# A change to a kernel

A Trainium2 kernel in raw Bass. Each change is traced through the code before it is run; then its result is given, and at the end why.

## The inputs

The reference program's inputs, by name, type and shape:

~~~text
x: float32 [16, 256, 128]
ctx_1024: float32 [16, 64, 128]
L0_attn_gamma: float32 [128]
L0_attn_w_q: float32 [128, 1024]
L0_attn_w_kv: float32 [128, 2048]
L0_attn_null_kv: float32 [16, 4, 64]
L0_attn_q_scale: float32 [64]
L0_attn_k_scale: float32 [64]
L0_attn_w_out: float32 [1024, 128]
L0_xattn_wq: float32 [16, 8, 8]
L0_xattn_bq: float32 [16, 8]
L0_xattn_wk: float32 [16, 8, 8]
L0_xattn_bk: float32 [16, 8]
L0_xattn_wv: float32 [16, 8, 8]
L0_xattn_bv: float32 [16, 8]
L0_xattn_wo: float32 [128, 128]
L0_xattn_bo: float32 [128]
L0_ffn_W1: float32 [8, 512, 128]
L0_ffn_b1: float32 [8, 512]
L0_ffn_W2: float32 [8, 128, 512]
L0_ffn_b2: float32 [8, 128]
~~~

## The kernel

This version passes the check below. Parts that the changes do not touch are left out, as marked.

~~~python
import math
from contextlib import ExitStack
import numpy as np
import concourse.bass as bass
from concourse import mybir
F32 = mybir.dt.float32
F32R = mybir.dt.float32r
ALU = mybir.AluOpType
ACT = mybir.ActivationFunctionType
AX = mybir.AxisListType
P = 128
NB, SEQ = 16, 256
NT = SEQ // P
H, DH = 16, 64
HP = H // 2
HD = H * DH
NULLS = 2
NN = H * NULLS
CTX = 64
XH, XD = 16, 8
GROUPS = 8
INTER = 512
OC = INTER // P
EPS = 1e-5
ATTN_SCALE = 8.0
SEED_SCALE = 65536.0
MASKED = 1e30
QK_CHUNKS = 8
V_CHUNKS = 8
QK_DVE, QK_ACT = (0, 1, 3, 5), (2, 4, 6, 7)
V_DVE, V_ACT = (2,), (0, 1, 3, 4, 5, 6, 7)
PC = 12
TILE_PC = (4, 8)
XC = 4
def slopes():
    start = 2.0 ** (-2.0 ** (-(math.log2(H) - 3.0)))
    return np.array([start * start ** i for i in range(H)], dtype=np.float32)
class Steps:
    def __init__(self, sem):
        self.sem, self.n, self.offset = sem, 0, 0
    def mark(self, ins):
        ins.then_inc(self.sem, 1)
        self.n += 1
    def value(self):
        return self.n + self.offset
    def wait(self, eng):
        eng.wait_ge(self.sem, self.value())
    def enter_loop(self, i, per_turn):
        self.offset, self.before, self.per_turn = i * per_turn, self.n, per_turn
    def leave_loop(self, turns):
        assert self.n - self.before == self.per_turn, ("steps of a turn", self.n - self.before)
        self.n, self.offset = self.before + turns * self.per_turn, 0
def chunks_to(chunks, n, c):
    return len(chunks) * n + sum(k <= c for k in chunks)
def score_heads(t, c):
    n = 4 if t == 0 else 2
    return [2 * (n * (c // 2) + j) + c % 2 for j in range(n)]
def need(eng, sem, value):
    if not (isinstance(value, int) and value <= 0):
        eng.wait_ge(sem, value)
def program(nc, x, ctxT, gamma, w_q, w_kv, wqT, wvT, wout, nk, nvT, q_scale, k_scale,
            xwq, xwk, xwv, xbq, xbk, xbv, xwoT, xbo, w1b, w2T, b2, ident_in, dist_in, nullbias_in,
            hmask_in, out):
    with ExitStack() as ctx:
        def sb(name, shape, dt=F32):
            return ctx.enter_context(nc.sbuf_tensor(name, shape, dt))
        def sem(name):
            return ctx.enter_context(nc.semaphore(name))
        psS = [ctx.enter_context(nc.psum_tensor(f"psS{k}", [P, 512], F32)) for k in range(2)]
        psT = [ctx.enter_context(nc.psum_tensor(f"psT{k}", [P, 512], F32)) for k in range(2)]
        psJ = [ctx.enter_context(nc.psum_tensor(f"psJ{k}", [P, 512], F32)) for k in range(2)]
        psY = [ctx.enter_context(nc.psum_tensor(f"psY{k}", [P, 512], F32)) for k in range(2)]
        ident = sb("ident", [P, P])
        dist = sb("dist", [P, SEQ])
        alibi = sb("alibi", [P, H, SEQ])
        nullbias = sb("nullbias", [P, NT, NN])
        hmask = sb("hmask", [P, XH])
        gam = sb("gam", [P, 1])
        qks2 = sb("qks2", [P, 2])
# ... lines 80 to 86 left out
        null_v = sb("null_v", [NN, P])
        nkrow = sb("nkrow", [NN, 2 * DH])
# ... lines 89 to 91 left out
        nkT = sb("nkT", [P, NN])
# ... lines 93 to 150 left out
        LN = ("ln1", "ln2", "ln3", "ln4")
# ... lines 152 to 158 left out
        wqk_raw = pr[1][:, 0:8, :].rearrange("p h k -> p (h k)")
        wvT_s, wout_s = (pr[1][:, 8 + 4 * k:12 + 4 * k, :].rearrange("p h k -> p (h k)")
                         .rearrange("p (c d) -> p c d", c=HP) for k in range(2))
        wqT_s = pr[0][:, 0:8, :]
        nvT_s = pr[0][:, 8:10, :].rearrange("p h k -> p (h k)").rearrange("p (c n) -> p c n", c=HP)
        ctxT_s = xp[0][:].rearrange("p h k -> p (h k)")
        w_loaded = sem("w_loaded")
        c_loaded = sem("c_loaded")
        n_loaded = sem("n_loaded")
        h_loaded = sem("h_loaded")
        a_loaded = sem("a_loaded")
        g_loaded = sem("g_loaded")
        xin_loaded = sem("xin_loaded")
        xres_loaded = sem("xres_loaded")
        ffn_loaded = sem("ffn_loaded")
        stored = sem("stored")
        nkT_ready = sem("nkT_ready")
        wn_ready = sem("wn_ready")
        m_ready = sem("m_ready")
# ... lines 178 to 205 left out
        wn_split = sem("wn_split")
        m_split = sem("m_split")
        nullv_copied = sem("nullv_copied")
        alibi_ready = sem("alibi_ready")
        xn_ready = sem("xn_ready")
        xnT_split = sem("xnT_split")
        ssq_ready = sem("ssq_ready")
# ... lines 213 to 227 left out
        h2_added = sem("h2_added")
        x3_ready = sem("x3_ready")
        var_ready = {n: sem(f"{n}_var_ready") for n in LN}
        act_step = sem("act_step")
        nkseed_ready = sem("nkseed_ready")
        nkT_copied = sem("nkT_copied")
        kvx_copied = sem("kvx_copied")
# ... lines 235 to 264 left out
        FIRST = 2
        TURNS = (NB - 2 - FIRST) // 2
        def schedule(eng, iteration, steps=None, per_turn=0):
            for i in range(FIRST):
                iteration(i, i % 2 == 1, (i - 1) // 2)
# ... lines 270 to 278 left out
        def stages(i):
            if isinstance(i, int):
                return i + 2 < NB, i + 1 < NB, i >= 1, i >= 2
            return True, True, True, True
        block = ctx.enter_context(nc.Block())
        @block.sync
        def _(sp):
            sp.dma_start(xin[:], x_dram[:, 0]).then_inc(xin_loaded, 16)
            sp.dma_start(ident[:], ident_in).then_inc(c_loaded, 16)
            sp.dma_start(wqk_raw[:, 0:HD], w_q).then_inc(w_loaded, 16)
            sp.dma_start(gam[:], gamma).then_inc(c_loaded, 16)
            sp.dma_start(wqk_raw[:, HD:2 * HD], w_kv[:, 0:HD]).then_inc(w_loaded, 16)
            sp.dma_start(nkrow[:, 0:DH], nk).then_inc(n_loaded, 16)
            sp.dma_start(nksc[:, 0:DH], q_scale.rearrange("d a -> a d").broadcast_to([NN, DH])).then_inc(n_loaded, 16)
            sp.dma_start(nksc[:, DH:2 * DH], k_scale.rearrange("d a -> a d").broadcast_to([NN, DH])).then_inc(n_loaded, 16)
            sp.dma_start(wqT_s, wqT).then_inc(h_loaded, 16)
            for half in range(2):
                sp.dma_start(qks2[half * DH:(half + 1) * DH, 0:1], q_scale).then_inc(c_loaded, 16)
                sp.dma_start(qks2[half * DH:(half + 1) * DH, 1:2], k_scale).then_inc(c_loaded, 16)
            sp.dma_start(wvT_s, wvT).then_inc(h_loaded, 16)
            sp.dma_start(wout_s, wout).then_inc(h_loaded, 16)
            sp.dma_start(nvT_s, nvT).then_inc(h_loaded, 16)
            sp.dma_start(dist[:], dist_in).then_inc(a_loaded, 16)
            sp.dma_start(nullbias[:], nullbias_in).then_inc(a_loaded, 16)
            sp.dma_start(xres[:], x_dram[:, 0]).then_inc(xres_loaded, 16)
            sp.dma_start(ctxT_s, ctxT).then_inc(g_loaded, 16)
            sp.dma_start(hmask[:], hmask_in).then_inc(g_loaded, 16)
            for k, (w, b) in enumerate(((xwq, xbq), (xwk, xbk), (xwv, xbv))):
                sp.dma_start(xw[:, k, :], w).then_inc(g_loaded, 16)
                sp.dma_start(xb[:, k:k + 1], b).then_inc(g_loaded, 16)
            sp.dma_start(xwo[:], xwoT).then_inc(g_loaded, 16)
            sp.dma_start(bo[:], xbo.broadcast_to([P, P])).then_inc(g_loaded, 16)
            def ffn_load(g):
                sp.dma_start(w1s[:], w1_dram[:, g]).then_inc(ffn_loaded, 16)
                sp.dma_start(w2s[:], w2_dram[:, g]).then_inc(ffn_loaded, 16)
                sp.dma_start(b2s[:], b2[g]).then_inc(ffn_loaded, 16)
            ffn_load(0)
            def iteration(i, w, g):
                d, a, c, e = stages(i)
                if d:
                    sp.wait_ge(xn_ready, i + 2)
                    sp.dma_start(xin[:], x_dram[:, i + 2]).then_inc(xin_loaded, 16)
                if e:
                    sp.wait_ge(x3_ready, i - 1)
                    sp.dma_start(out_dram[:, i - 2], x3[:]).then_inc(stored, 16)
                if w and not (isinstance(g, int) and g + 1 >= GROUPS):
                    sp.wait_ge(w12raw_ready, g + 1)
                    sp.wait_ge(w12raw_copied, 2 * g + 2)
                    ffn_load(g + 1)
                if a:
                    sp.wait_ge(y_added, NT * (i + 1))
                    sp.dma_start(xres[:], x_dram[:, i + 1]).then_inc(xres_loaded, 16)
            sp.wait_ge(xn_ready, 1)
            sp.dma_start(xin[:], x_dram[:, 1]).then_inc(xin_loaded, 16)
            schedule(sp, iteration)
            sp.wait_ge(x3_ready, NB - 1)
            sp.dma_start(out_dram[:, NB - 2], x3[:]).then_inc(stored, 16)
            sp.wait_ge(x3_ready, NB)
            sp.dma_start(out_dram[:, NB - 1], x3[:]).then_inc(stored, 16)
            sp.wait_ge(stored, 16 * NB)
        @block.tensor
        def _(pe):
            read = {}
            def take(bank, read_by, value):
                if bank in read:
                    need(pe, *read[bank])
                read[bank] = (read_by, value)
            def split_product(dst, hi, lo, whi, wlo):
                pe.matmul(dst, hi, whi, start=True, stop=False)
                pe.matmul(dst, hi, wlo, start=False, stop=False)
                return pe.matmul(dst, lo, whi, start=False, stop=True)
            def turn_null_keys():
                pe.wait_ge(nkrow_ready, 1)
                take('J0', nkT_copied, 1)
                pe.transpose(psJ[0][:, 0:NN], nkrow[:], ident[0:NN, 0:NN]).then_inc(nkT_ready, 1)
            def merged_nulls():
                pe.wait_ge(nkT_copied, 1)
                pe.wait_ge(h_loaded, 16 * 4)
                take('J0', wn_split, 1)
                take('J1', wn_split, 1)
                for h in list(range(0, H, 2)) + list(range(1, H, 2)):
                    r = slice(DH * (h % 2), DH * (h % 2) + DH)
                    mm = pe.matmul(psJ[h % 2][:, NULLS * (h // 2):NULLS * (h // 2 + 1)], wqT_s[r, h // 2, :],
                                   nkT[r, NULLS * h:NULLS * (h + 1)], start=True, stop=True)
                mm.then_inc(wn_ready, 1)
            def merged_values():
                for c in range(H // 4):
                    take(f'J{c % 2}', m_split, c + 1)
                    for j, h in enumerate(score_heads(0, c)):
                        r = slice(DH * (h % 2), DH * (h % 2) + DH)
                        mm = pe.matmul(psJ[c % 2][:, P * j:P * (j + 1)], wvT_s[r, h // 2, :],
                                       wout_s[r, h // 2, :], start=True, stop=True)
                    mm.then_inc(m_ready, 1)
                take('J0', nullv_copied, 1)
                for p in range(HP):
                    mm = pe.matmul(psJ[0][0:NN, 0:P], nvT_s[:, p, :], wout_s[:, p, :],
                                   start=(p == 0), stop=(p == HP - 1))
                mm.then_inc(nullv_ready, 1)
            def context_kv():
                pe.wait_ge(g_loaded, 16 * 10)
                for k in range(4):
                    take(f'J{(k + 1) % 2}', kvx_copied, k + 1)
                    pe.matmul(psJ[(k + 1) % 2][:], xw[:, 1 + k // 2, :], ctxT_s[:, 512 * (k % 2):512 * (k % 2) + 512],
                              start=True, stop=True).then_inc(kvx_ready, 1)
            def xn_turn(n):
                pe.wait_ge(xn_ready, n + 1)
                take('J0', xnT_split, n + 1)
                for t in range(NT):
                    mm = pe.transpose(psJ[0][:, P * t:P * (t + 1)], xn[:, t, :], ident[:])
                mm.then_inc(xnT_ready, 1)
            def project_qk(n, c):
                if c == 0:
                    pe.wait_ge(xnT_split, n + 1)
                if isinstance(n, int) and n == 0 and c < 4:
                    pe.wait_ge(wsplit_ready, c + 1)
                t, j = c // 4, c % 4
                if c in QK_ACT:
                    take(f'J{c % 2}', qk_copied_act, chunks_to(QK_ACT, n, c))
                else:
                    take(f'J{c % 2}', qk_copied_dve, chunks_to(QK_DVE, n, c))
                tok, col = slice(P * t, P * (t + 1)), slice(512 * j, 512 * (j + 1))
                split_product(psJ[c % 2][:], xnT_hi[:, tok], xnT_lo[:, tok],
                              wqk_hi[:, col], wqk_lo[:, col]).then_inc(qk_ready, 1)
            def project_nulls(n):
                if isinstance(n, int) and n == 0:
                    pe.wait_ge(wn_split, 1)
                take('J0', nullraw_copied, n + 1)
                for t in range(NT):
                    tok = slice(P * t, P * (t + 1))
                    mm = split_product(psJ[0][:, NN * t:NN * (t + 1)], xnT_hi[:, tok], xnT_lo[:, tok],
                                       wn_hi[:], wn_lo[:])
                mm.then_inc(nullraw_ready, 1)
            def project_v(n, c):
                t, j = c // 4, c % 4
                if isinstance(n, int) and n == 0 and c < 4:
                    pe.wait_ge(m_split, 2 * (c // 2) + 2)
                if c in V_ACT:
                    take(f'J{c % 2}', v_copied_act, chunks_to(V_ACT, n, c))
                else:
                    take(f'J{c % 2}', v_copied_dve, chunks_to(V_DVE, n, c))
                tok, col = slice(P * t, P * (t + 1)), slice(512 * j, 512 * (j + 1))
                split_product(psJ[c % 2][:], xnT_hi[:, tok], xnT_lo[:, tok],
                              m_hi[:, col], m_lo[:, col]).then_inc(v_ready, 1)
            def turn_qk(n, c):
                t, half, isk = c // 4, (c // 2) % 2, c % 2
                if half == 0:
                    pe.wait_ge(qk_normed, 2 * NT * n + 2 * t + isk + 1)
                take(f'S{isk}', kT_copied if isk else qT_copied, 2 * NT * n + c // 2 + 1)
                for j in range(4):
                    col = HD * isk + P * (4 * half + j)
                    mm = pe.transpose(psS[isk][:, P * j:P * (j + 1)], qk[t][:, col:col + P], ident[:])
                mm.then_inc(qkT_ready, 1)
            def scores(b, t, c):
                heads, keys = (4, P) if t == 0 else (2, SEQ)
                if t == 0 and c == 0:
                    pe.wait_ge(kT_copied, 2 * NT * b + 1)
                before = 4 * c if t == 0 else H + 2 * c
                k = c % 2
                take(f'S{k}', scores_masked, NT * H * b + before + heads)
                for j, h in enumerate(score_heads(t, c)):
                    r = slice(DH * (h % 2), DH * (h % 2) + DH)
                    mm = pe.matmul(psS[k][:, keys * j:keys * (j + 1)], qT[r, h // 2, P * t:P * (t + 1)],
                                   kT[r, h // 2, 0:keys], start=True, stop=True)
                mm.then_inc(scores_ready, 1)
            def evacuated(b, c):
                if c % 2 == 0:
                    pe.wait_ge(pT_copied_dve, (PC // 2) * b + c // 2 + 1)
                else:
                    pe.wait_ge(pT_copied_act, (PC // 2) * b + c // 2 + 1)
            def turn_probs(b, c):
                t, first = (0, 0) if c < TILE_PC[0] else (1, TILE_PC[0])
                pe.wait_ge(probs_normed, PC * b + c + 1)
                if c >= 2:
                    evacuated(b, c - 2)
                for j in range(4):
                    blk = 4 * (c - first) + j
                    h, kt = blk // (t + 1), blk % (t + 1)
                    mm = pe.transpose(psT[c % 2][:, P * j:P * (j + 1)], pr[t][:, h, P * kt:P * (kt + 1)], ident[:])
                mm.then_inc(probsT_ready, 1)
            def weigh_values(b, c):
                t, first = (0, 0) if c < TILE_PC[0] else (1, TILE_PC[0])
                if c == 0:
                    pe.wait_ge(v_copied_dve, len(V_DVE) * (b + 1))
                    pe.wait_ge(v_copied_act, len(V_ACT) * (b + 1))
                    need(pe, h2_added, b - 1)
                evacuated(b, c)
                for j in range(4):
                    blk = 4 * (c - first) + j
                    h, kt = blk // (t + 1), blk % (t + 1)
                    mm = pe.matmul(psY[t][:, 0:P], pT[c % 4][:, P * j:P * (j + 1)], val[:, kt, P * h:P * (h + 1)],
                                   start=(blk == 0), stop=False)
                mm.then_inc(pv_done, 1)
            def turn_nulls(b, t):
                pe.wait_ge(pnn_ready, NT * b + t + 1)
                take('J1', pnT_copied, NT * b + t + 1)
                pe.transpose(psJ[1][0:NN, 0:P], pnn[:, t, :], ident[:]).then_inc(nullT_ready, 1)
            def weigh_nulls(b, t):
                pe.wait_ge(pnT_copied, NT * b + t + 1)
                pe.matmul(psY[t][:, 0:P], pnT[:, t, :], null_v[:], start=False, stop=True).then_inc(y_ready, 1)
# ... lines 478 to 483 left out
            def cross_q(b):
                pe.wait_ge(x1T_copied, b + 1)
                take('J0', xqT_copied, b + 1)
                pe.matmul(psJ[0][:, 0:SEQ], xw[:, 0, :], x1T[:], start=True, stop=True).then_inc(xqT_ready, 1)
            def cross_scores(b, k):
                t, half = k // 2, k % 2
# ... lines 490 to 493 left out
                pe.matmul(psS[half][:], xqT[:, P * t:P * (t + 1)],
                          kexp[:, 8 * half:8 * half + 8, :].rearrange("p h k -> p (h k)"),
                          start=True, stop=True).then_inc(xscores_ready, 1)
            def cross_values(b, c):
                pe.wait_ge(vexp_ready, b + 1)
# ... lines 499 to 546 left out
                    mm = pe.matmul(psY[0][:, P * t:P * (t + 1)], x2T[:, P * t:P * (t + 1)], w12[:, 0, :],
                                   start=True, stop=True)
                mm.then_inc(h2_ready, 1)
            pe.wait_ge(c_loaded, 16 * 6)
            xn_turn(0)
            for c in range(4):
                project_qk(0, c)
            turn_null_keys()
            for c in range(4, QK_CHUNKS):
                project_qk(0, c)
            merged_nulls()
            project_nulls(0)
            merged_values()
            for c in range(4):
                project_v(0, c)
            for k in range(4):
                turn_qk(0, 2 * k)
                turn_qk(0, 2 * k + 1)
                if k < 2:
                    project_v(0, 4 + k)
            def iteration(i, w, g):
# ... lines 568 to 584 left out
                        project_qk(i + 1, k + 1)
                scores(i, 1, 3)
                turn_probs(i, 0)
                turn_probs(i, 1)
                turn_nulls(i, 0)
                for k in range(4):
                    scores(i, 1, 4 + k)
                    weigh_values(i, k)
                    if k < 2:
                        turn_probs(i, k + 2)
                weigh_nulls(i, 0)
                for k in range(4):
# ... lines 597 to 663 left out
        def _(dve):
            steps = Steps(dve_step)
            def wait_apart(semaphore, value):
                if not isinstance(value, int):
                    value = dve.to_reg(value)
                dve.wait_ge(xin_loaded, 16)
                dve.wait_ge(semaphore, value)
            def ln_begin(name, src, tiles, count):
                for t in tiles:
                    steps.mark(dve.bn_stats(st[name][:, t, :], src[:, t, :]))
                wait_apart(dve_step, steps.value())
                for t in tiles:
                    steps.mark(dve.bn_aggr(mv[name][:, t, :], st[name][:, t, :]))
                steps.wait(dve)
                a, z = tiles[0], tiles[-1] + 1
                dve.tensor_scalar(ve[name][:, a:z], mv[name][:, a:z, 1], EPS, None, ALU.add).then_inc(var_ready[name], 1)
            def newton(y0, v, tmp, res, half):
                steps.mark(dve.tensor_tensor(tmp, y0, y0, ALU.mult))
# ... lines 682 to 685 left out
            def ln_end(name, src, dst, tiles, count):
                dve.wait_ge(seed_ready[name], count)
                a, z = tiles[0], tiles[-1] + 1
                steps.mark(newton(sd[name][:, a:z], ve[name][:, a:z], nw[name][:, a:z], rs[name][:, a:z], 0.5))
                steps.wait(dve)
                for t in tiles:
                    last = dve.tensor_scalar(dst[:, t, :], src[:, t, :], mv[name][:, t, 0:1], rs[name][:, t:t + 1],
                                             ALU.subtract, ALU.mult)
                    if t != tiles[-1]:
                        steps.mark(last)
                return last
            def scale_rows():
                dve.wait_ge(c_loaded, 16 * 6)
                dve.scalar_tensor_tensor(out=kscale[:], in0=qks2[:, 0:1], scalar=-ATTN_SCALE * SEED_SCALE,
                                         in1=qks2[:, 1:2], op0=ALU.mult, op1=ALU.mult).then_inc(kscale_ready, 1)
            def split_wqk(c):
                dve.wait_ge(w_loaded, 16 * (c // 2 + 1))
                col = slice(512 * c, 512 * (c + 1))
                steps.mark(dve.tensor_copy(wqk_hi[:, col], wqk_raw[:, col]))
                steps.wait(dve)
                dve.tensor_tensor(wqk_lo[:, col], wqk_raw[:, col], wqk_hi[:, col].bitcast(F32),
                                  ALU.subtract).then_inc(wsplit_ready, 1)
            def null_squares():
                dve.wait_ge(n_loaded, 16 * 3)
                steps.mark(dve.tensor_tensor(nksq[:], nkrow[:, 0:DH], nkrow[:, 0:DH], ALU.mult))
                steps.mark(dve.scalar_tensor_tensor(out=nksc[:, 0:DH], in0=nksc[:, 0:DH],
                                                    scalar=-ATTN_SCALE * SEED_SCALE, in1=nksc[:, DH:2 * DH],
                                                    op0=ALU.mult, op1=ALU.mult))
                steps.wait(dve)
                steps.mark(dve.tensor_reduce(nkst[:, 0:1], nksq[:], AX.X, ALU.add))
                steps.wait(dve)
                dve.tensor_scalar(nkst[:, 1:2], nkst[:, 0:1], 1e-24, None, ALU.max).then_inc(nkssq_ready, 1)
            def norm_null_keys():
                dve.wait_ge(nkseed_ready, 1)
                steps.mark(newton(nkst[:, 3:4], nkst[:, 1:2], nkst[:, 4:5], nkst[:, 5:6], 0.5 * SEED_SCALE))
                steps.wait(dve)
                steps.mark(dve.scalar_tensor_tensor(out=nkrow[:, 0:DH], in0=nkrow[:, 0:DH], scalar=nkst[:, 5:6],
                                                    in1=nksc[:, 0:DH], op0=ALU.mult, op1=ALU.mult))
                steps.wait(dve)
                dve.tensor_copy(nkrow[:, DH:2 * DH], nkrow[:, 0:DH]).then_inc(nkrow_ready, 1)
            def split_wn():
                dve.wait_ge(wn_ready, 1)
                hi, lo = (w[:].rearrange("p (c r n) -> p c r n", r=2, n=NULLS) for w in (wn_hi, wn_lo))
                ps = [psJ[r][:, 0:NN // 2].rearrange("p (c n) -> p c n", n=NULLS) for r in range(2)]
                for r in range(2):
                    steps.mark(dve.tensor_copy(hi[:, :, r, :], ps[r]))
                steps.wait(dve)
                for r in range(2):
                    last = dve.tensor_tensor(lo[:, :, r, :], ps[r], hi[:, :, r, :].bitcast(F32), ALU.subtract)
                    if r == 0:
                        steps.mark(last)
                last.then_inc(wn_split, 1)
            def split_m(c):
                dve.wait_ge(m_ready, c + 1)
                hi, lo = (m[:].rearrange("p (c r d) -> p c r d", r=2, d=P)[:, 4 * (c // 2):4 * (c // 2) + 4, c % 2, :]
                          for m in (m_hi, m_lo))
                ps = psJ[c % 2][:].rearrange("p (c d) -> p c d", d=P)
                steps.mark(dve.tensor_copy(hi, ps))
                steps.wait(dve)
                dve.tensor_tensor(lo, ps, hi.bitcast(F32), ALU.subtract).then_inc(m_split, 1)
            def copy_null_v():
                dve.wait_ge(nullv_ready, 1)
                dve.tensor_copy(null_v[:], psJ[0][0:NN, 0:P]).then_inc(nullv_copied, 1)
            def make_alibi():
                dve.wait_ge(a_loaded, 32)
                for h, s in enumerate(slopes()):
                    dve.tensor_scalar(alibi[:, h, :], dist[:], float(s), None, ALU.mult).then_inc(alibi_ready, 1)
            def ln1_begin(n):
                dve.wait_ge(xin_loaded, 16 * (n + 1))
                ln_begin("ln1", xin, (0, 1), n + 1)
            def ln1_end(n):
                ln_end("ln1", xin, xn, (0, 1), n + 1).then_inc(xn_ready, 1)
            def split_xnT(n):
                dve.wait_ge(xnT_ready, n + 1)
                steps.mark(dve.tensor_scalar(xnT_hi[:], psJ[0][:, 0:SEQ], gam[:], None, ALU.mult))
                steps.wait(dve)
                dve.scalar_tensor_tensor(out=xnT_lo[:], in0=psJ[0][:, 0:SEQ], scalar=gam[:],
                                         in1=xnT_hi[:].bitcast(F32), op0=ALU.mult,
                                         op1=ALU.subtract).then_inc(xnT_split, 1)
            def sum_squares(n, t, half):
                dve.wait_ge(qk_squared, 2 * (NT * n + t) + half + 1)
                steps.mark(dve.tensor_reduce(ssq[:, t, H * half:H * (half + 1)],
                                             sq[:, HD * half:HD * (half + 1)].rearrange("p (h d) -> p h d", d=DH),
                                             AX.X, ALU.add))
            def floor_squares(t):
                steps.wait(dve)
                dve.tensor_scalar(ssq[:, t, :], ssq[:, t, :], 1e-24, None, ALU.max).then_inc(ssq_ready, 1)
            def norms(n, t):
                dve.wait_ge(qkseed_ready, NT * n + t + 1)
                newton(seedq[:, t, :], ssq[:, t, :], newt[:, t, :], rn[:, t, :], 0.5 * SEED_SCALE).then_inc(rn_ready, 1)
            def null_scores(n):
                dve.wait_ge(nullraw_copied, n + 1)
                dve.wait_ge(rn_ready, NT * (n + 1))
                steps.mark(dve.tensor_tensor(nullmul[:].rearrange("p t (h n) -> p t h n", n=NULLS),
                                             nullraw[:].rearrange("p t (h n) -> p t h n", n=NULLS),
                                             rn[:, :, 0:H].unsqueeze(3).broadcast_to([P, NT, H, NULLS]), ALU.mult))
                steps.wait(dve)
                steps.mark(dve.tensor_tensor(nullneg[:], nullmul[:], nullbias[:], ALU.add))
                steps.wait(dve)
                steps.mark(dve.tensor_reduce(nullmin[:], nullneg[:].rearrange("p t (h n) -> p t h n", n=NULLS),
                                             AX.X, ALU.min))
                steps.wait(dve)
            def copy_qk(n, c):
                t, j = c // 4, c % 4
                dve.wait_ge(qk_ready, QK_CHUNKS * n + c + 1)
                dve.tensor_copy(qk[t][:, 512 * j:512 * (j + 1)], psJ[c % 2][:]).then_inc(qk_copied_dve, 1)
            def copy_v(n, c):
                dve.wait_ge(v_ready, V_CHUNKS * n + c + 1)
                dve.tensor_copy(val[:, c // 4, 512 * (c % 4):512 * (c % 4) + 512], psJ[c % 2][:]).then_inc(v_copied_dve, 1)
            def copy_qT(n, k):
                t, half = k // 2, k % 2
                dve.wait_ge(qkT_ready, 4 * NT * n + 2 * k + 1)
                dve.tensor_copy(qT[:, 4 * half:4 * half + 4, P * t:P * (t + 1)],
                                psS[0][:].rearrange("p (c k) -> p c k", c=4)).then_inc(qT_copied, 1)
            def mask_scores(b, t, chunks):
                keys = P if t == 0 else SEQ
                for c in chunks:
                    wait_apart(scores_ready, PC * b + (0 if t == 0 else TILE_PC[0]) + c + 1)
                    for j, h in enumerate(score_heads(t, c)):
                        dve.tensor_tensor_reduce(pr[t][:, h, :], psS[c % 2][:, keys * j:keys * (j + 1)],
# ... lines 806 to 813 left out
            def denominators(b, t):
# ... lines 815 to 819 left out
                dve.tensor_tensor(pnn[:, t, :].rearrange("p (h n) -> p h n", n=NULLS), dparts[:, t, :, 1:1 + NULLS],
                                  rden[:, t, :].unsqueeze(2).broadcast_to([P, H, NULLS]),
                                  ALU.mult).then_inc(pnn_ready, 1)
            def copy_pT(b, c):
                dve.wait_ge(probsT_ready, PC * b + c + 1)
                need(dve, pv_done, PC * b + c - 3)
                dve.tensor_copy(pT[c % 4][:], psT[c % 2][:]).then_inc(pT_copied_dve, 1)
            def add_y(b, t):
                dve.wait_ge(y_ready, NT * b + t + 1)
                if t == 0:
                    dve.wait_ge(xres_loaded, 16 * (b + 1))
                dve.tensor_tensor(r1[:, t, :], psY[t][:, 0:P], xres[:, t, :], ALU.add).then_inc(y_added, 1)
            def ln2_begin(b, t):
                dve.wait_ge(y_added, NT * b + t + 1)
                ln_begin("ln2", r1, (t,), NT * b + t + 1)
            def ln2_end(b, t):
                ln_end("ln2", r1, x1, (t,), NT * b + t + 1).then_inc(x1_ready, 1)
# ... lines 837 to 845 left out
            def cross_denominators(b, t):
                dve.wait_ge(xexp_done, NT * b + t + 1)
                steps.mark(dve.tensor_reduce(xden[:, t, :], xp[t][:], AX.X, ALU.add))
                steps.wait(dve)
                dve.reciprocal(xrden[:, t, :], xden[:, t, :]).then_inc(xrden_ready, 1)
            def add_y2(b):
                dve.wait_ge(xpv_done, XC * (b + 1))
                dve.wait_ge(x1b_ready, b + 1)
                dve.tensor_tensor(r2[:], psY[0][:, 0:SEQ].rearrange("p (t d) -> p t d", t=NT), x1b[:],
                                  ALU.add).then_inc(y2_added, 1)
            def ln3_begin(b):
                dve.wait_ge(y2_added, b + 1)
                ln_begin("ln3", r2, (0, 1), b + 1)
            def ln3_end(b):
                ln_end("ln3", r2, x2, (0, 1), b + 1).then_inc(x2_ready, 1)
# ... lines 861 to 867 left out
            def ln4_end(b):
                need(dve, stored, 16 * b)
                ln_end("ln4", r3, x3, (0, 1), b + 1).then_inc(x3_ready, 1)
            ln1_begin(0)
            scale_rows()
            ln1_end(0)
            split_wqk(0)
            split_xnT(0)
            split_wqk(1)
            null_squares()
            copy_qk(0, 0)
            split_wqk(2)
            copy_qk(0, 1)
            split_wqk(3)
            norm_null_keys()
            copy_qk(0, 3)
            copy_qk(0, 5)
            for half in range(2):
                sum_squares(0, 0, half)
            floor_squares(0)
            split_wn()
            norms(0, 0)
            split_m(0)
            for half in range(2):
                sum_squares(0, 1, half)
            floor_squares(1)
            split_m(1)
            norms(0, 1)
            split_m(2)
            split_m(3)
            copy_null_v()
            dve.wait_ge(a_loaded, 32)
            null_scores(0)
            for c in V_DVE:
                copy_v(0, c)
            copy_qT(0, 0)
            make_alibi()
            for k in range(1, 2 * NT):
                copy_qT(0, k)
            dve.wait_ge(alibi_ready, H)
            ln1_begin(1)
            ln1_end(1)
# ... lines 910 to 1007 left out
        def _(act):
            steps = Steps(act_step)
            act.preload_act_table_set("natural_log_exp_and_others")
            def rsqrt_seed(v, tmp, res, scale):
                steps.mark(act.activation(tmp, v, ACT.Ln, scale=scale))
                steps.wait(act)
                return act.activation(res, tmp, ACT.Exp, scale=-0.5)
            def ln_seed(name, tiles, count):
                act.wait_ge(var_ready[name], count)
                a, z = tiles[0], tiles[-1] + 1
                rsqrt_seed(ve[name][:, a:z], lv[name][:, a:z], sd[name][:, a:z], 1.0).then_inc(seed_ready[name], 1)
            def null_keys_seed():
                act.wait_ge(nkssq_ready, 1)
                rsqrt_seed(nkst[:, 1:2], nkst[:, 2:3], nkst[:, 3:4], SEED_SCALE).then_inc(nkseed_ready, 1)
            def copy_nkT():
                act.wait_ge(nkT_ready, 1)
                act.activation(nkT[:], psJ[0][:, 0:NN], ACT.Copy).then_inc(nkT_copied, 1)
            def context_kv():
                act.wait_ge(g_loaded, 16 * 10)
                for k in range(4):
                    act.wait_ge(kvx_ready, k + 1)
                    dst = (kTx, vTx)[k // 2][:, 512 * (k % 2):512 * (k % 2) + 512]
                    act.activation(dst, psJ[(k + 1) % 2][:], ACT.Identity,
                                   bias=xb[:, 1 + k // 2:2 + k // 2]).then_inc(kvx_copied, 1)
            def copy_qk(n, c):
                t, j = c // 4, c % 4
                act.wait_ge(qk_ready, QK_CHUNKS * n + c + 1)
                act.activation(qk[t][:, 512 * j:512 * (j + 1)], psJ[c % 2][:], ACT.Copy).then_inc(qk_copied_act, 1)
            def square_qk(n, t, half):
                act.wait_ge(qk_copied_act, chunks_to(QK_ACT, n, 4 * t + 2 * half + 1))
                act.wait_ge(qk_copied_dve, chunks_to(QK_DVE, n, 4 * t + 2 * half + 1))
                if half == 0:
                    need(act, ssq_ready, NT * n + t)
                col = slice(HD * half, HD * (half + 1))
                act.activation(sq[:, col], qk[t][:, col], ACT.Square).then_inc(qk_squared, 1)
            def qk_seed(n, t):
                act.wait_ge(ssq_ready, NT * n + t + 1)
                rsqrt_seed(ssq[:, t, :], lnq[:, t, :], seedq[:, t, :], SEED_SCALE).then_inc(qkseed_ready, 1)
            def copy_nullraw(n):
                act.wait_ge(nullraw_ready, n + 1)
                act.activation(nullraw[:].rearrange("p t n -> p (t n)"), psJ[0][:, 0:NT * NN],
                               ACT.Copy).then_inc(nullraw_copied, 1)
            def copy_v(n, c):
                act.wait_ge(v_ready, V_CHUNKS * n + c + 1)
                act.activation(val[:, c // 4, 512 * (c % 4):512 * (c % 4) + 512], psJ[c % 2][:],
                               ACT.Copy).then_inc(v_copied_act, 1)
            def copy_kT(n, k):
                t, half = k // 2, k % 2
                act.wait_ge(qkT_ready, 4 * NT * n + 2 * k + 2)
                act.activation(kT[:, 4 * half:4 * half + 4, P * t:P * (t + 1)],
                               psS[1][:].rearrange("p (c k) -> p c k", c=4), ACT.Copy,
                               scale=kscale[:]).then_inc(kT_copied, 1)
            def exponentials(b, t, chunks):
                for c in chunks:
                    for j, h in enumerate(score_heads(t, c)):
                        act.wait_ge(scores_masked, NT * H * b + H * t + len(score_heads(t, c)) * c + j + 1)
                        act.activation(pr[t][:, h, :], pr[t][:, h, :], ACT.Exp, bias=nmin[:, t, h:h + 1], scale=-1.0,
                                       accum_out=dparts[:, t, h, 0:1]).then_inc(exp_done, 1)
            def null_exponentials(b, t):
                act.wait_ge(nulld_ready, NT * b + t + 1)
                act.activation(dparts[:, t, :, 1:1 + NULLS], nulld[:, t, :].rearrange("p (h n) -> p h n", n=NULLS),
                               ACT.Exp).then_inc(pn_ready, 1)
            def copy_pnT(b, t):
                act.wait_ge(nullT_ready, NT * b + t + 1)
                act.activation(pnT[:, t, :], psJ[1][0:NN, 0:P], ACT.Copy).then_inc(pnT_copied, 1)
            def copy_pT(b, c):
                act.wait_ge(probsT_ready, PC * b + c + 1)
                need(act, pv_done, PC * b + c - 3)
                act.activation(pT[c % 4][:], psT[c % 2][:], ACT.Copy).then_inc(pT_copied_act, 1)
            def copy_x1T(b):
                act.wait_ge(x1T_ready, b + 1)
                act.activation(x1T[:], psJ[1][:, 0:SEQ], ACT.Copy).then_inc(x1T_copied, 1)
            def copy_xqT(b):
                act.wait_ge(xqT_ready, b + 1)
                act.activation(xqT[:], psJ[0][:, 0:SEQ], ACT.Identity, bias=xb[:, 0:1]).then_inc(xqT_copied, 1)
            def cross_exponentials(b, t):
                act.wait_ge(xs_sub, XC * b + 2 * (t + 1))
                act.activation(xp[t][:], xp[t][:], ACT.Exp, scale=float(XD) ** -0.5).then_inc(xexp_done, 1)
            def copy_xv(b, c):
                act.wait_ge(xv_ready, 2 * b + c + 1)
                act.activation(xv[:, 4 * c:4 * c + 4, :].rearrange("p c d -> p (c d)"), psJ[c][:],
                               ACT.Copy).then_inc(xv_copied, 1)
            def copy_w12raw(g):
                act.wait_ge(w12raw_ready, g + 1)
                act.activation(w12raw[:, 0, :], psJ[0][:, 0:P], ACT.Copy).then_inc(w12raw_copied, 1)
                act.activation(w12raw[:, 1, :], psJ[0][:, P:P + 1].broadcast_to([P, P]), ACT.Identity,
                               bias=b2s[:]).then_inc(w12raw_copied, 1)
            def copy_w12(g):
                act.wait_ge(w12_ready, g + 1)
                act.activation(w12[:].rearrange("p a d -> p (a d)"), psJ[1][:, 0:2 * P], ACT.Copy).then_inc(w12_copied, 1)
            def copy_xpT(b, k):
                act.wait_ge(xprobsT_ready, XC * b + k + 1)
                need(act, xpv_done, XC * b + k - 1)
                act.activation(xpT[k % 2][:], psT[k % 2][:], ACT.Copy).then_inc(xpT_copied, 1)
            def copy_x2T(b):
                act.wait_ge(x2T_ready, b + 1)
                act.activation(x2T[:], psJ[0][:, 0:SEQ], ACT.Copy).then_inc(x2T_copied, 1)
            ln_seed("ln1", (0, 1), 1)
            null_keys_seed()
            copy_qk(0, 2)
            copy_nkT()
            copy_qk(0, 4)
            copy_qk(0, 6)
            square_qk(0, 0, 0)
            copy_qk(0, 7)
            square_qk(0, 0, 1)
            qk_seed(0, 0)
            copy_nullraw(0)
            square_qk(0, 1, 0)
            square_qk(0, 1, 1)
            qk_seed(0, 1)
            copy_v(0, 0)
            copy_v(0, 1)
            copy_v(0, 3)
            act.wait_ge(kscale_ready, 1)
            for k in range(2 * NT):
                copy_kT(0, k)
# ... lines 1125 to 1241 left out
            def norm_cross(b):
                for t in range(NT):
                    pool.wait_ge(xrden_ready, NT * b + t + 1)
                    pool.tensor_tensor(xp[t][:], xp[t][:], xrden[:, t, :].unsqueeze(2).broadcast_to([P, XH, CTX]),
                                       ALU.mult).then_inc(xprobs_normed, 1)
# ... lines 1247 to 1289 left out
DVE_STEPS_A_TURN = 108
ACT_STEPS_A_TURN = 14
def kernel(x, ctx_1024, L0_attn_gamma, L0_attn_w_q, L0_attn_w_kv, L0_attn_null_kv, L0_attn_q_scale,
# ... lines 1293 to 1296 left out
    def pairs(w):
        return w.reshape(HP, P, w.shape[1]).transpose(1, 0, 2)
    def block_diagonal(w):
        w = np.asarray(w)
        m = np.zeros((P, P), w.dtype)
        for h in range(XH):
            m[XD * h:XD * (h + 1), XD * h:XD * (h + 1)] = w[h].T
        return m
    w_q, w_kv, w_out = np.asarray(L0_attn_w_q), np.asarray(L0_attn_w_kv), np.asarray(L0_attn_w_out)
# ... lines 1306 to 1310 left out
    dist = np.where(k_pos > q_pos, MASKED, q_pos - k_pos).astype(np.float32)
    null_dist = (np.arange(SEQ).reshape(NT, P, 1, 1) + NULLS - np.arange(NULLS)).astype(np.float32)
    nullbias = (null_dist * slopes()[None, None, :, None]).reshape(NT, P, NN).transpose(1, 0, 2)
# ... lines 1314 to 1345 left out
    args = {n: nc.dram_tensor(n, a.shape, mybir.dt.from_np(a.dtype), kind="ExternalInput").ap()
            for n, a in arrays.items()}
    out = nc.dram_tensor("out", (NB, SEQ, P), F32, kind="ExternalOutput").ap()
# ... lines 1349 to 1352 left out
~~~

## The check

Each version is built for the chip and then run in the instruction-level simulator with its race detector on. The run must end, and the outputs must be finite and agree with the reference within bounds. A version can fail by a data race, a semaphore race, a deadlock, NaN or inf, wrong values, a read of memory that it has not written, or a refusal by the build. The simulator fills memory that was never written with NaN and refuses most reads of bytes that still belong to an earlier tile.

## Change 1, to the kernel above

~~~diff
--- before.py
+++ after.py
@@ -164,9 +164,11 @@
         ctxT_s = xp[0][:].rearrange("p h k -> p (h k)")
         w_loaded = sem("w_loaded")
         c_loaded = sem("c_loaded")
+        s_loaded = sem("s_loaded")
         n_loaded = sem("n_loaded")
         h_loaded = sem("h_loaded")
         a_loaded = sem("a_loaded")
+        b_loaded = sem("b_loaded")
         g_loaded = sem("g_loaded")
         xin_loaded = sem("xin_loaded")
         xres_loaded = sem("xres_loaded")
@@ -206,7 +208,6 @@
         wn_split = sem("wn_split")
         m_split = sem("m_split")
         nullv_copied = sem("nullv_copied")
-        alibi_ready = sem("alibi_ready")
         xn_ready = sem("xn_ready")
         xnT_split = sem("xnT_split")
         ssq_ready = sem("ssq_ready")
@@ -228,6 +229,7 @@
         h2_added = sem("h2_added")
         x3_ready = sem("x3_ready")
         var_ready = {n: sem(f"{n}_var_ready") for n in LN}
+        alibi_ready = sem("alibi_ready")
         act_step = sem("act_step")
         nkseed_ready = sem("nkseed_ready")
         nkT_copied = sem("nkT_copied")
@@ -287,19 +289,19 @@
             sp.dma_start(ident[:], ident_in).then_inc(c_loaded, 16)
             sp.dma_start(wqk_raw[:, 0:HD], w_q).then_inc(w_loaded, 16)
             sp.dma_start(gam[:], gamma).then_inc(c_loaded, 16)
+            sp.dma_start(dist[:], dist_in).then_inc(a_loaded, 16)
             sp.dma_start(wqk_raw[:, HD:2 * HD], w_kv[:, 0:HD]).then_inc(w_loaded, 16)
             sp.dma_start(nkrow[:, 0:DH], nk).then_inc(n_loaded, 16)
             sp.dma_start(nksc[:, 0:DH], q_scale.rearrange("d a -> a d").broadcast_to([NN, DH])).then_inc(n_loaded, 16)
             sp.dma_start(nksc[:, DH:2 * DH], k_scale.rearrange("d a -> a d").broadcast_to([NN, DH])).then_inc(n_loaded, 16)
             sp.dma_start(wqT_s, wqT).then_inc(h_loaded, 16)
-            for half in range(2):
-                sp.dma_start(qks2[half * DH:(half + 1) * DH, 0:1], q_scale).then_inc(c_loaded, 16)
-                sp.dma_start(qks2[half * DH:(half + 1) * DH, 1:2], k_scale).then_inc(c_loaded, 16)
             sp.dma_start(wvT_s, wvT).then_inc(h_loaded, 16)
             sp.dma_start(wout_s, wout).then_inc(h_loaded, 16)
             sp.dma_start(nvT_s, nvT).then_inc(h_loaded, 16)
-            sp.dma_start(dist[:], dist_in).then_inc(a_loaded, 16)
-            sp.dma_start(nullbias[:], nullbias_in).then_inc(a_loaded, 16)
+            for half in range(2):
+                sp.dma_start(qks2[half * DH:(half + 1) * DH, 0:1], q_scale).then_inc(s_loaded, 16)
+                sp.dma_start(qks2[half * DH:(half + 1) * DH, 1:2], k_scale).then_inc(s_loaded, 16)
+            sp.dma_start(nullbias[:], nullbias_in).then_inc(b_loaded, 16)
             sp.dma_start(xres[:], x_dram[:, 0]).then_inc(xres_loaded, 16)
             sp.dma_start(ctxT_s, ctxT).then_inc(g_loaded, 16)
             sp.dma_start(hmask[:], hmask_in).then_inc(g_loaded, 16)
@@ -349,29 +351,28 @@
                 return pe.matmul(dst, lo, whi, start=False, stop=True)
             def turn_null_keys():
                 pe.wait_ge(nkrow_ready, 1)
-                take('J0', nkT_copied, 1)
-                pe.transpose(psJ[0][:, 0:NN], nkrow[:], ident[0:NN, 0:NN]).then_inc(nkT_ready, 1)
+                take('T0', nkT_copied, 1)
+                pe.transpose(psT[0][:, 0:NN], nkrow[:], ident[0:NN, 0:NN]).then_inc(nkT_ready, 1)
             def merged_nulls():
-                pe.wait_ge(nkT_copied, 1)
                 pe.wait_ge(h_loaded, 16 * 4)
-                take('J0', wn_split, 1)
-                take('J1', wn_split, 1)
+                take('T0', wn_split, 1)
+                take('T1', wn_split, 1)
                 for h in list(range(0, H, 2)) + list(range(1, H, 2)):
                     r = slice(DH * (h % 2), DH * (h % 2) + DH)
-                    mm = pe.matmul(psJ[h % 2][:, NULLS * (h // 2):NULLS * (h // 2 + 1)], wqT_s[r, h // 2, :],
+                    mm = pe.matmul(psT[h % 2][:, NULLS * (h // 2):NULLS * (h // 2 + 1)], wqT_s[r, h // 2, :],
                                    nkT[r, NULLS * h:NULLS * (h + 1)], start=True, stop=True)
                 mm.then_inc(wn_ready, 1)
-            def merged_values():
-                for c in range(H // 4):
-                    take(f'J{c % 2}', m_split, c + 1)
-                    for j, h in enumerate(score_heads(0, c)):
-                        r = slice(DH * (h % 2), DH * (h % 2) + DH)
-                        mm = pe.matmul(psJ[c % 2][:, P * j:P * (j + 1)], wvT_s[r, h // 2, :],
-                                       wout_s[r, h // 2, :], start=True, stop=True)
-                    mm.then_inc(m_ready, 1)
-                take('J0', nullv_copied, 1)
+            def merged_values(c):
+                take(f'S{c % 2}', m_split, c + 1)
+                for j, h in enumerate(score_heads(0, c)):
+                    r = slice(DH * (h % 2), DH * (h % 2) + DH)
+                    mm = pe.matmul(psS[c % 2][:, P * j:P * (j + 1)], wvT_s[r, h // 2, :],
+                                   wout_s[r, h // 2, :], start=True, stop=True)
+                mm.then_inc(m_ready, 1)
+            def null_values():
+                take('T0', nullv_copied, 1)
                 for p in range(HP):
-                    mm = pe.matmul(psJ[0][0:NN, 0:P], nvT_s[:, p, :], wout_s[:, p, :],
+                    mm = pe.matmul(psT[0][0:NN, 0:P], nvT_s[:, p, :], wout_s[:, p, :],
                                    start=(p == 0), stop=(p == HP - 1))
                 mm.then_inc(nullv_ready, 1)
             def context_kv():
@@ -547,7 +548,7 @@
                     mm = pe.matmul(psY[0][:, P * t:P * (t + 1)], x2T[:, P * t:P * (t + 1)], w12[:, 0, :],
                                    start=True, stop=True)
                 mm.then_inc(h2_ready, 1)
-            pe.wait_ge(c_loaded, 16 * 6)
+            pe.wait_ge(c_loaded, 16 * 2)
             xn_turn(0)
             for c in range(4):
                 project_qk(0, c)
@@ -555,10 +556,16 @@
             for c in range(4, QK_CHUNKS):
                 project_qk(0, c)
             merged_nulls()
+            merged_values(0)
+            merged_values(1)
             project_nulls(0)
-            merged_values()
-            for c in range(4):
-                project_v(0, c)
+            project_v(0, 0)
+            project_v(0, 1)
+            merged_values(2)
+            merged_values(3)
+            null_values()
+            project_v(0, 2)
+            project_v(0, 3)
             for k in range(4):
                 turn_qk(0, 2 * k)
                 turn_qk(0, 2 * k + 1)
@@ -585,11 +592,13 @@
                         project_qk(i + 1, k + 1)
                 scores(i, 1, 3)
                 turn_probs(i, 0)
+                scores(i, 1, 4)
                 turn_probs(i, 1)
                 turn_nulls(i, 0)
                 for k in range(4):
-                    scores(i, 1, 4 + k)
                     weigh_values(i, k)
+                    if k < 3:
+                        scores(i, 1, 5 + k)
                     if k < 2:
                         turn_probs(i, k + 2)
                 weigh_nulls(i, 0)
@@ -695,7 +704,7 @@
                         steps.mark(last)
                 return last
             def scale_rows():
-                dve.wait_ge(c_loaded, 16 * 6)
+                dve.wait_ge(s_loaded, 16 * 4)
                 dve.scalar_tensor_tensor(out=kscale[:], in0=qks2[:, 0:1], scalar=-ATTN_SCALE * SEED_SCALE,
                                          in1=qks2[:, 1:2], op0=ALU.mult, op1=ALU.mult).then_inc(kscale_ready, 1)
             def split_wqk(c):
@@ -726,7 +735,7 @@
             def split_wn():
                 dve.wait_ge(wn_ready, 1)
                 hi, lo = (w[:].rearrange("p (c r n) -> p c r n", r=2, n=NULLS) for w in (wn_hi, wn_lo))
-                ps = [psJ[r][:, 0:NN // 2].rearrange("p (c n) -> p c n", n=NULLS) for r in range(2)]
+                ps = [psT[r][:, 0:NN // 2].rearrange("p (c n) -> p c n", n=NULLS) for r in range(2)]
                 for r in range(2):
                     steps.mark(dve.tensor_copy(hi[:, :, r, :], ps[r]))
                 steps.wait(dve)
@@ -739,17 +748,13 @@
                 dve.wait_ge(m_ready, c + 1)
                 hi, lo = (m[:].rearrange("p (c r d) -> p c r d", r=2, d=P)[:, 4 * (c // 2):4 * (c // 2) + 4, c % 2, :]
                           for m in (m_hi, m_lo))
-                ps = psJ[c % 2][:].rearrange("p (c d) -> p c d", d=P)
+                ps = psS[c % 2][:].rearrange("p (c d) -> p c d", d=P)
                 steps.mark(dve.tensor_copy(hi, ps))
                 steps.wait(dve)
                 dve.tensor_tensor(lo, ps, hi.bitcast(F32), ALU.subtract).then_inc(m_split, 1)
             def copy_null_v():
                 dve.wait_ge(nullv_ready, 1)
-                dve.tensor_copy(null_v[:], psJ[0][0:NN, 0:P]).then_inc(nullv_copied, 1)
-            def make_alibi():
-                dve.wait_ge(a_loaded, 32)
-                for h, s in enumerate(slopes()):
-                    dve.tensor_scalar(alibi[:, h, :], dist[:], float(s), None, ALU.mult).then_inc(alibi_ready, 1)
+                dve.tensor_copy(null_v[:], psT[0][0:NN, 0:P]).then_inc(nullv_copied, 1)
             def ln1_begin(n):
                 dve.wait_ge(xin_loaded, 16 * (n + 1))
                 ln_begin("ln1", xin, (0, 1), n + 1)
@@ -869,18 +874,17 @@
                 need(dve, stored, 16 * b)
                 ln_end("ln4", r3, x3, (0, 1), b + 1).then_inc(x3_ready, 1)
             ln1_begin(0)
-            scale_rows()
             ln1_end(0)
             split_wqk(0)
             split_xnT(0)
             split_wqk(1)
-            null_squares()
             copy_qk(0, 0)
             split_wqk(2)
             copy_qk(0, 1)
             split_wqk(3)
+            null_squares()
+            copy_qk(0, 3)
             norm_null_keys()
-            copy_qk(0, 3)
             copy_qk(0, 5)
             for half in range(2):
                 sum_squares(0, 0, half)
@@ -888,22 +892,22 @@
             split_wn()
             norms(0, 0)
             split_m(0)
+            split_m(1)
             for half in range(2):
                 sum_squares(0, 1, half)
             floor_squares(1)
-            split_m(1)
+            split_m(2)
             norms(0, 1)
-            split_m(2)
             split_m(3)
             copy_null_v()
-            dve.wait_ge(a_loaded, 32)
+            copy_v(0, 2)
+            scale_rows()
+            copy_qT(0, 0)
+            copy_qT(0, 1)
+            dve.wait_ge(b_loaded, 16)
             null_scores(0)
-            for c in V_DVE:
-                copy_v(0, c)
-            copy_qT(0, 0)
-            make_alibi()
-            for k in range(1, 2 * NT):
-                copy_qT(0, k)
+            copy_qT(0, 2)
+            copy_qT(0, 3)
             dve.wait_ge(alibi_ready, H)
             ln1_begin(1)
             ln1_end(1)
@@ -1019,9 +1023,13 @@
             def null_keys_seed():
                 act.wait_ge(nkssq_ready, 1)
                 rsqrt_seed(nkst[:, 1:2], nkst[:, 2:3], nkst[:, 3:4], SEED_SCALE).then_inc(nkseed_ready, 1)
+            def make_alibi(heads):
+                act.wait_ge(a_loaded, 16)
+                for h in heads:
+                    act.activation(alibi[:, h, :], dist[:], ACT.Copy, scale=float(slopes()[h])).then_inc(alibi_ready, 1)
             def copy_nkT():
                 act.wait_ge(nkT_ready, 1)
-                act.activation(nkT[:], psJ[0][:, 0:NN], ACT.Copy).then_inc(nkT_copied, 1)
+                act.activation(nkT[:], psT[0][:, 0:NN], ACT.Copy).then_inc(nkT_copied, 1)
             def context_kv():
                 act.wait_ge(g_loaded, 16 * 10)
                 for k in range(4):
@@ -1103,21 +1111,23 @@
                 act.wait_ge(x2T_ready, b + 1)
                 act.activation(x2T[:], psJ[0][:, 0:SEQ], ACT.Copy).then_inc(x2T_copied, 1)
             ln_seed("ln1", (0, 1), 1)
+            make_alibi(range(8))
+            copy_qk(0, 2)
             null_keys_seed()
-            copy_qk(0, 2)
+            copy_qk(0, 4)
             copy_nkT()
-            copy_qk(0, 4)
+            square_qk(0, 0, 0)
             copy_qk(0, 6)
-            square_qk(0, 0, 0)
+            square_qk(0, 0, 1)
             copy_qk(0, 7)
-            square_qk(0, 0, 1)
             qk_seed(0, 0)
-            copy_nullraw(0)
             square_qk(0, 1, 0)
             square_qk(0, 1, 1)
-            qk_seed(0, 1)
+            copy_nullraw(0)
             copy_v(0, 0)
             copy_v(0, 1)
+            qk_seed(0, 1)
+            make_alibi(range(8, H))
             copy_v(0, 3)
             act.wait_ge(kscale_ready, 1)
             for k in range(2 * NT):
~~~

### Trace

1. The hunks in order.
   - New semaphores `s_loaded` and `b_loaded`; `alibi_ready` is created elsewhere.
   - Sync queue: `dist` loads earlier on `a_loaded`, now its only load. The four `qks2` loads move to `s_loaded`, and `nullbias` moves to `b_loaded`.
   - PE setup: null keys and merged nulls move from psJ to psT. Merged values move to psS, one chunk per call. `null_values` uses psT[0]. The opening wait becomes `c_loaded, 16 * 2`, and the prologue order changes.
   - PE loop: `scores(i, 1, 4)` moves before `turn_probs(i, 1)`, and scores 5 to 7 move after `weigh_values`.
   - DVE: `scale_rows` waits `s_loaded, 64`. `split_wn`, `split_m` and `copy_null_v` read the new banks. `make_alibi` leaves, and the prologue is reordered.
   - ACT: `make_alibi(heads)` arrives, `copy_nkT` reads psT[0], and the prologue is reordered.

2. Load counts. `c_loaded` now has exactly two increments of 16 (ident, gam), and PE waits for 32. `s_loaded` has four, and the wait is 64. `a_loaded` and `b_loaded` have one each, with waits of 16. Every new wait takes the full total, which the Trainium skill's DMA page requires before the data counts as landed. No partial sum can satisfy one of them.

3. Does `split_xnT(0)` read `gam` unguarded, now that `scale_rows` and its wait for 96 come later? It starts with `dve.wait_ge(xnT_ready, n + 1)`. PE raises that semaphore on a transpose issued after `pe.wait_ge(c_loaded, 16 * 2)`, so the gam load precedes the read through PE.

4. Alibi. ACT writes `alibi[:, h, :]` for h 0–7 and then 8–15, each by `ACT.Copy` with an immediate scale from fp32 SBUF, a legal operand. Sixteen increments come from one engine. DVE keeps `dve.wait_ge(alibi_ready, H)` with H = 16 before `ln1_begin(1)` and the later code. The only printed load of `dist` is the one that ACT waits for. The product is dist times the slope, as before; 1e30 times a slope below 1 is finite.

5. The T banks. `turn_null_keys` finds no entry for T0 and sets (nkT_copied, 1). The explicit nkT wait in `merged_nulls` is deleted; does that expose nkT? `take('T0', wn_split, 1)` first calls `need` on the stored (nkT_copied, 1), so the wait remains and precedes the matmuls. T1 is fresh. `null_values` takes T0 and waits `wn_split` 1, which DVE raises on the last of its four operations, after its reads of both banks. Even heads write T0 and odd heads T1, so the two row tiles do not share a bank.

6. `take('T0', nullv_copied, 1)` leaves an entry, but the printed `turn_probs` never takes T0, and `weigh_nulls` waits only `pnT_copied`. The old J0 take in `project_v(0, 0)` waited for `nullv_copied`. Is `null_v`, or the read of psT[0], now loose?
   - For null_v: `weigh_nulls(0, 0)` waits `pnT_copied`; ACT raises it after `nullT_ready`; PE raises that after `pnn_ready`; DVE raises that in `denominators`, which is later on its queue than `copy_null_v`.
   - For psT[0]: `turn_probs(0, 0)` waits `probs_normed`. The probabilities come from ACT exponentials that wait `scores_masked`, raised by DVE after `copy_null_v`.
   - Does a later DVE increment cover an earlier DVE instruction? The Trainium skill's PSUM page gives VectorE a strict FIFO queue and increments on completion, and its vector page says the next operation starts after the pipe empties. `ln_end` rests on this too: tile 0 of `xn` is covered only by tile 1's `xn_ready`. Both accesses are ordered.

7. The S banks. `merged_values(0)` and `(1)` write S0 and S1 fresh. Chunk 2 waits `m_split` 1, and chunk 3 waits 2. `turn_qk(0, 0)` then waits `m_split` 3 for S0, and `turn_qk(0, 1)` waits 4 for S1. `split_m(c)` reads psS[c % 2] after `m_ready` c + 1. Even chunks use row tile 0 in S0 and odd chunks use row tile 64 in S1.

8. The J banks. After `project_qk(0, 7)`, `project_nulls` waits `qk_copied_act` 3. `project_v(0, 0)` waits `nullraw_copied` 1 and `m_split` 2; `project_v(0, 1)` waits `qk_copied_act` 4. Chunk 2 waits `m_split` 4 and `v_copied_act` 1, chunk 3 waits 2, chunk 4 waits `v_copied_dve` 1, and chunk 5 waits `v_copied_act` 3. Columns 0–1023 of m come from splits 0 and 1, which matches the wait of 2.

9. Does the new prologue lock?
   - DVE reaches `null_squares` after wsplit 4. ACT meanwhile does ln_seed, alibi 0–7, copy_qk 2 and the null seed. DVE's `copy_qk(0, 3)` needs qk_ready 4, which PE reaches before `turn_null_keys`. `norm_null_keys` then gets its seed and raises `nkrow_ready`. PE goes on, ACT copies chunk 4, then nkT; chunks 5 to 7 follow.
   - `qk_seed(0, 0)` needs ssq 1, from two squares that ACT has already issued.
   - DVE does split_wn, norms(0, 0), split_m 0 and 1. PE's nulls proceed, and V chunks 0 and 1 once ACT copies nullraw. ACT's copy_v 0 and 1 need only `m_split` 2.
   - DVE's second sums need `qk_squared` 4, issued on ACT before nullraw. `norms(0, 1)` needs `qk_seed(0, 1)`, after copy_v 1, which is available. Then split_m(3), null_v and `copy_v(0, 2)`.
   - `scale_rows` raises `kscale_ready` before the qT copies, so ACT's `copy_kT` can start. `copy_qT(0, 1)` needs `qkT_ready` 3, from `turn_qk(0, 2)`, which waits `qT_copied` 1. No cycle appears. `null_scores` waits b_loaded, nullraw and rn_ready 2, all met.

10. Memory reuse. `wqk_raw`, `wvT_s` and `wout_s` lie in pr[1]; `wqT_s` and `nvT_s` lie in pr[0]. DVE overwrites pr in `mask_scores`, after its own waits on `wn_ready`, `m_ready` 4 and `nullv_ready`, so the PE readers have finished.

11. The PE loop. The old order was scores 4, weigh 0, turn 2, scores 5, weigh 1, turn 3, scores 6, weigh 2, scores 7, weigh 3. The new one is scores 4 (before turn 1), weigh 0, scores 5, turn 2, weigh 1, scores 6, turn 3, weigh 2, scores 7, weigh 3. Chunks 4–7 each occur once, and the sequence on S0 and S1 is unchanged. Scores 4 waits for the mask of chunk 2, scores 5 for chunk 3 and scores 6 for chunk 4. A lock would need DVE to place `copy_pT(i, 2)` before mask 3, or something similar. The DVE body of `iteration` is left out, so this stays open without evidence of a fault.

12. Step counts. The loop bodies of DVE and ACT are not edited in printed lines. The ACT alibi calls mark no step and lie in the prologue, so the 108 and 14 per turn stand.

13. Weighing. No printed access is unordered and no wait is unreachable. The riskiest new access is the read of `null_v` without a `nullv_copied` wait; `pe.wait_ge(pnT_copied, NT * b + t + 1)` closes it through `pnn_ready`. What remains is the unseen DVE loop order against the moved scores. The forecast is a pass.

Verdict before the run: it passes the check (chance of passing: 85 in 100).

### Result

The version failed with a semaphore race.

~~~text
SemaphoreRace: DVE (I-2889) waits for semaphore $100 w_loaded >= 16, which can be met by SP (I-54) (incremented it to 16) and also by SP (I-57) (incremented it to 32): on hardware the wait may pass after either.
~~~

## Trying a fix

The message names the wait in `split_wqk(0)`, `dve.wait_ge(w_loaded, 16 * (c // 2 + 1))`, which asks for 16. I-54 and I-57 are evidently the two `wqk_raw` loads; their totals are 16 and 32. Nothing orders the second load's increments after the first's or after the wait, so part increments of both can sum to 16. Chunks 0 and 1 may then read columns of `w_q` that have not landed. Before the change, DVE first ran `scale_rows` with `c_loaded, 16 * 6`, counting `qks2` loads queued behind both weight loads; that likely settled both increments for the checker. Moving `scale_rows` away exposed the partial wait. The repair can count both loads. Waiting for the full 32 needs no further semaphore. The other printed setup waits on batches already take full totals.

~~~diff
--- before.py
+++ after.py
@@ -709,5 +709,5 @@
                                          in1=qks2[:, 1:2], op0=ALU.mult, op1=ALU.mult).then_inc(kscale_ready, 1)
             def split_wqk(c):
-                dve.wait_ge(w_loaded, 16 * (c // 2 + 1))
+                dve.wait_ge(w_loaded, 16 * 2)
                 col = slice(512 * c, 512 * (c + 1))
                 steps.mark(dve.tensor_copy(wqk_hi[:, col], wqk_raw[:, col]))
~~~

Only two loads increment `w_loaded`, 32 in all, so 32 means that both have landed and no uncounted increment remains. Both are issued without waiting for DVE, so the larger wait closes no cycle; no semaphore or step count changes. `gam`, `dist`, `nullbias` and `qks2` keep full waits. The remaining risk is a fault the first one hid, above all the moved scores against the left-out DVE loop order. A pass is likely. Chance of passing: 86 in 100.

The patched version passed the check.

The run confirms that counting both loads removes the race, and that no second fault fails the check; it was not run on a chip. The patch cures the fault but adds more order than needed: chunks 0 and 1 read only `w_q` columns, yet now also wait for `w_kv`. It gives up overlap between them. A semaphore for each load would keep it. All else in change 1 stays.

## Why change 1 failed

The rule that decides the case: on a semaphore shared by several DMAs, where earlier waits had not already ensured that the count was reached, an increment that a wait for at least a count did not count, and that no earlier wait had ensured to have landed, is safe only when it is ordered after the wait, or after the increments that the wait counted. The `w_kv` load's was ordered after neither.

The protection before the change was `scale_rows()`, whose last four counted loads were queued after both weight loads. By the Trainium skill's DMA page, a semaphore increment lands after every earlier write of its SDMA engine. The 64-partition `qks2` loads likely use all 16 engines, so that wait covered the weights.

A chip can be harmed: the same page says that when two DMAs in flight share a semaphore, the later one's engine completions can fill the count, so `tensor_copy` may read part of `w_q` before it lands.

The trace in hindsight. Step 2 counted only the new waits and called them full totals; `w_loaded`, unedited, was never counted. Its first wait asks for 16 out of 32.

Step 3 came nearest. It noted that `scale_rows` "and its wait for 96 come later", but asked only whether `gam` lost its guard, and not what else relied on that wait. Nor does a wait for 96 come later: the change replaces it with `dve.wait_ge(s_loaded, 16 * 4)`, as step 1 had listed. The printed sync queue shows the `qks2` loads after both `w_loaded` loads, and the old DVE order shows `scale_rows()` before `split_wqk(0)`, with only `ln1_end(0)` between them. That exposed the partial wait before the run.

Step 13's "No printed access is unordered" is therefore false. Its open point, the moved scores against the unseen DVE loop order, caused no failure: the patched version keeps them and passed.

Step 6 overstated the vector page, which also says that an instruction that is not held starts earlier, and that DRAIN is no data-visibility fence. The strict FIFO queue and the completion-attached increments, which the step also names, are the ground that holds there.

To carry over. When a change moves or weakens a wait, list the waits ordered after it, on its own engine or on another through a semaphore, that ask for a partial count of a semaphore shared by several DMAs, and check whether the moved wait was what ensured that all those DMAs had landed. A partial wait may stay where each uncounted increment is ordered after the wait or after the increments that it counted.
